# A change to a kernel

A Trainium2 kernel in raw Bass. Each change is traced through the code before it is run; then its result is given, and at the end why.

## The inputs

From the reference program:

~~~python
kernel_name = 'mk_prb_d1_jaxref_r8_0ee447'
~~~

The reference program's inputs, by name, type and shape:

~~~text
L0_attn_hidden_states: float32 [8, 256, 512]
L0_attn_Wq: float32 [4096, 512]
L0_attn_bq: float32 [4096]
L0_attn_Wk: float32 [1024, 512]
L0_attn_bk: float32 [1024]
L0_attn_Wv: float32 [1024, 512]
L0_attn_bv: float32 [1024]
L0_attn_Wo: float32 [512, 4096]
L0_attn_M: float32 [8, 128, 128]
L0_attn_z: float32 [8, 128]
L0_ffn_w: int8 [512, 512]
L0_ffn_w_scale: float32 [512, 512]
L0_ffn_b: float32 [512]
~~~

## The kernel

This version passes the check below. Parts that the changes do not touch are left out, as marked.

~~~python
from contextlib import ExitStack
import concourse.bass as bass
from concourse import mybir
F32 = mybir.dt.float32
F32R = mybir.dt.float32r
BF16 = mybir.dt.bfloat16
I8 = mybir.dt.int8
I32 = mybir.dt.int32
ALU = mybir.AluOpType
ACT = mybir.ActivationFunctionType
AX = mybir.AxisListType
LN_EPS = 1e-5
DEN_EPS = 1e-6
def retrieval_and_dense(nc, x_d, xT_d, WqT_d, bq_d, WoT_d, MT_d, z_d, w_d, wscale_d, b_d, out_d):
    P = 128
    T, _, HID = x_d.shape
    G, D = z_d.shape
    R, K, _, E = WqT_d.shape
# ... lines 19 to 28 stand in the diff
    with ExitStack() as ctx:
        def sb(name, shape, dt=F32):
            return ctx.enter_context(nc.sbuf_tensor(name, shape, dt))
        def bank(name):
            return ctx.enter_context(nc.psum_tensor(name, [P, 512], F32))
        def sem(name):
            return ctx.enter_context(nc.semaphore(name))
# ... lines 36 to 43 stand in the diff
        wd_lo = sb("wd_lo", [P, K, HID], F32R)
        P_hi = sb("P_hi", [P, G, HID], F32R)
        P_lo = sb("P_lo", [P, G, HID], F32R)
        Wo_sum = sb("Wo_sum", [P, 2, HID])
        MT = sb("MT", [P, G, D])
        bq_b = sb("bq_b", [P, E])
# ... lines 50 to 59 stand in the diff
        neg_half = sb("neg_half", [P, 1])
        stats = sb("stats", [P, 2, 6])
        meanvar = sb("meanvar", [P, T, 2])
        vareps = sb("vareps", [P, T])
        rstd = sb("rstd", [P, T])
        den = sb("den", [P, G])
        den_e = sb("den_e", [P, G])
        rden = sb("rden", [P, 2, G])
        warm_b = sb("warm_b", [P, HID], BF16)
# ... lines 69 to 86 stand in the diff
            return [attn_ps[(T - 1) % 2], q_ps[0]][c][:, 0:HID // 2]
        x_in = [sem(f"x_in{t}") for t in range(T)]
        xT_in = [sem(f"xT_in{t}") for t in range(T)]
        wq_in = [sem(f"wq_in{k}") for k in range(K)]
        stage_in = [sem(f"stage_in{s}") for s in range(SLOTS)]
        w_in, wscale_in, bq_in, z_in, b_in, M_in = (
            sem(n) for n in ("w_in", "wscale_in", "bq_in", "z_in", "b_in", "M_in"))
        warm_set = sem("warm_set")
        consts_set = sem("consts_set")
        stats_set = sem("stats_set")
        meanvar_ready = sem("meanvar_ready")
        vareps_ready = sem("vareps_ready")
        rstd_ready = sem("rstd_ready")
        mean_filled = sem("mean_filled")
        mean_copied = sem("mean_copied")
        xc_by_dve = sem("xc_by_dve")
        xc_by_pool = sem("xc_by_pool")
        xT_hi_ready = sem("xT_hi_ready")
        xT_lo_ready = sem("xT_lo_ready")
        wq_hi_ready = sem("wq_hi_ready")
        wq_lo_by_dve = sem("wq_lo_by_dve")
        wq_lo_by_pool = sem("wq_lo_by_pool")
        w_cast = sem("w_cast")
        wd_by_pool = sem("wd_by_pool")
        wd_by_dve = sem("wd_by_dve")
        wd_hi_ready = sem("wd_hi_ready")
        wd_lo_ready = sem("wd_lo_ready")
# ... lines 114 to 120 left out
        q_filled = sem("q_filled")
# ... lines 122 to 124 left out
        s_ready = sem("s_ready")
        sz_ready = sem("sz_ready")
        den_ready = sem("den_ready")
# ... lines 128 to 131 left out
        dense_filled = sem("dense_filled")
        dense_added = sem("dense_added")
# ... lines 134 to 143 left out
            else:
                eng.wait_ge(dve_pairs, DVE_HEADS.index(g) + 1)
        def wait_summed(eng, g):
            if g in POOL_HEADS:
                eng.wait_ge(pool_summed, POOL_HEADS.index(g) + 1)
            else:
# ... lines 150 to 167 stand in the diff
                        wait_pairs(sp, old)
                    else:
# ... lines 170 to 206 stand in the diff
                    wait_summed(sp, n // 2)
                load_x(t)
                load_xT(t)
                if t >= 10:
                    sp.wait_ge(attn_added, t - 9)
                    sp.dma_start(out_d[t - 10], x[:, t - 10, :]).then_inc(stored, 16)
            for t in range(T - 10, T - 1):
                sp.wait_ge(attn_added, t + 1)
                sp.dma_start(out_d[t], x[:, t, :]).then_inc(stored, 16)
            for c in range(2):
                cols = slice(c * HID // 2, (c + 1) * HID // 2)
                sp.wait_ge(attn_added, T + c)
                sp.dma_start(out_d[T - 1][:, cols], x[:, T - 1, cols]).then_inc(stored, 16)
            sp.wait_ge(stored, 16 * (T + 1))
        @block.gpsimd
        def _(pool):
            def rstd_of(t):
                pool.wait_ge(vareps_ready, t + 1)
                nc.gpsimd.tensor_tensor(rstd[:, t:t + 1], vareps[:, t:t + 1], neg_half[:], ALU.pow
                                        ).then_inc(rstd_ready, 1)
            def center(t):
                pool.wait_ge(mean_copied, t - 1)
                pool.wait_ge(xT_in[t], 16)
                nc.gpsimd.tensor_tensor(xT[:, t % XRING, :, :], xT[:, t % XRING, :, :],
# ... lines 231 to 243 stand in the diff
                first, second = stage(2 * g), stage(2 * g + 1)
                pool.wait_ge(stage_in[2 * g % SLOTS], 16 * (2 * g // SLOTS + 1))
                pool.wait_ge(stage_in[(2 * g + 1) % SLOTS], 16 * ((2 * g + 1) // SLOTS + 1))
                nc.gpsimd.tensor_tensor(first, first, second, ALU.add).then_inc(pool_pairs, 1)
                pool.wait_ge(pool_pairs, i + 1)
                if g >= 2:
                    pool.wait_ge(P_filled, g - 1)
                nc.gpsimd.tensor_tensor(Wo_sum[:, g % 2, :], first[:, :HID], first[:, HID:], ALU.add
                                        ).then_inc(pool_summed, 1)
# ... lines 253 to 260 stand in the diff
                    pool.wait_ge(b_in, 16)
                pool.wait_ge(dense_added, t + 1)
                nc.gpsimd.tensor_tensor(x[:, t, :], x[:, t, :], b_b[:], ALU.add).then_inc(b_added, 1)
            nc.gpsimd.memset(neg_half[:], -0.5).then_inc(consts_set, 1)
            nc.gpsimd.memset(ident[:], 0.0).then_inc(consts_set, 1)
# ... lines 266 to 310 stand in the diff
                act.wait_ge(mean_filled, t + 1)
                if t >= 4:
# ... lines 313 to 346 stand in the diff
            def copy_P_hi(g):
                act.wait_ge(P_filled, g + 1)
                nc.scalar.activation(P_hi[:, g, :], attn_ps[g % 2][:], ACT.Copy).then_inc(P_hi_ready, 1)
            def make_a(t):
                act.wait_ge(rden_ready, t + 1)
                act.wait_ge(sz_ready, 2 * t + 2)
                for g in range(G):
                    a_g = sbuf_s[:, t % SRING, g * D:(g + 1) * D]
                    last = nc.scalar.activation(a_g, a_g, ACT.Copy, scale=rden[:, t % 2, g:g + 1])
                last.then_inc(a_ready, 1)
            def copy_aT_hi(t):
                for h in range(2):
                    act.wait_ge(aT_filled, 2 * t + h + 1)
                    if t >= 2:
# ... lines 361 to 416 stand in the diff
        @block.vector
        def _(dve):
            def statistics(t):
                dve.wait_ge(x_in[t], 16)
                if t >= 2:
                    dve.wait_ge(meanvar_ready, t - 1)
                nc.vector.bn_stats(stats[:, t % 2, :], x[:, t, :]).then_inc(stats_set, 1)
            def mean_and_variance(t):
                dve.wait_ge(stats_set, t + 1)
                nc.vector.bn_aggr(meanvar[:, t, :], stats[:, t % 2, :]).then_inc(meanvar_ready, 1)
            def variance_eps(t):
                dve.wait_ge(meanvar_ready, t + 1)
                nc.vector.tensor_scalar_add(vareps[:, t:t + 1], meanvar[:, t, 1:2], LN_EPS).then_inc(vareps_ready, 1)
            def moments(t):
# ... lines 431 to 456 stand in the diff
                dve.wait_ge(wd_hi_ready, j + 1)
                nc.vector.tensor_tensor(wd_lo[:, ks, :], wd_raw[:, ks, :], wd_hi[:, ks, :].bitcast(F32), ALU.subtract
                                        ).then_inc(wd_lo_ready, 1)
            def sum_wo(g):
                i = DVE_HEADS.index(g)
                first, second = stage(2 * g), stage(2 * g + 1)
                dve.wait_ge(stage_in[2 * g % SLOTS], 16 * (2 * g // SLOTS + 1))
                dve.wait_ge(stage_in[(2 * g + 1) % SLOTS], 16 * ((2 * g + 1) // SLOTS + 1))
                nc.vector.tensor_tensor(first, first, second, ALU.add).then_inc(dve_pairs, 1)
                dve.wait_ge(dve_pairs, i + 1)
                if g >= 2:
                    dve.wait_ge(P_filled, g - 1)
                nc.vector.tensor_tensor(Wo_sum[:, g % 2, :], first[:, :HID], first[:, HID:], ALU.add
                                        ).then_inc(dve_summed, 1)
            def split_P_lo(g):
                dve.wait_ge(P_hi_ready, g + 1)
                nc.vector.tensor_tensor(P_lo[:, g, :], attn_ps[g % 2][:], P_hi[:, g, :].bitcast(F32), ALU.subtract
                                        ).then_inc(P_lo_ready, 1)
            def add_bias(t, h):
                if t == 0 and h == 0:
                    dve.wait_ge(bq_in, 16)
                if h == 0:
                    dve.wait_ge(rstd_ready, t + 1)
                    if t >= SRING:
                        dve.wait_ge(aT_filled, 2 * (t - SRING) + 2)
                dve.wait_ge(q_filled, 2 * t + h + 1)
                nc.vector.scalar_tensor_tensor(sbuf_s[:, t % SRING, halves(h)], q_bank(t, h)[:], rstd[:, t:t + 1],
                                               bq_b[:, halves(h)], ALU.mult, ALU.add).then_inc(q_biased, 1)
# ... lines 485 to 495 stand in the diff
                dve.wait_ge(den_e_ready, t + 1)
                if t >= 2:
                    dve.wait_ge(a_ready, t - 1)
# ... lines 499 to 505 stand in the diff
                    dve.wait_ge(aT_hi_ready, 2 * t + h + 1)
                    if t >= 2:
                        dve.wait_ge(attn_filled, t - 1)
                    gs = slice(h * GH, (h + 1) * GH)
                    nc.vector.tensor_tensor(aT_lo[:, t % 2, gs, :].rearrange("p g r -> p (g r)"), aT_ps[h][:],
                                            aT_hi[:, t % 2, gs, :].rearrange("p g r -> p (g r)").bitcast(F32),
                                            ALU.subtract).then_inc(aT_lo_ready, 1)
            def add_attn(t):
                dve.wait_ge(attn_filled, t + 1)
                dve.wait_ge(b_added, t + 1)
                nc.vector.tensor_tensor(x[:, t, :], attn_ps[t % 2][:], x[:, t, :], ALU.add).then_inc(attn_added, 1)
# ... lines 517 to 599 stand in the diff
                if t + 2 < T:
                    split_aT_lo(t + 2)
            for c in range(2):
                cols = slice(c * HID // 2, (c + 1) * HID // 2)
                dve.wait_ge(attn_filled, T + c)
                dve.wait_ge(b_added, T)
                nc.vector.tensor_tensor(x[:, T - 1, cols], last_attn_ps(c), x[:, T - 1, cols], ALU.add
                                        ).then_inc(attn_added, 1)
        @block.tensor
        def _(pe):
            def three_passes(out, x_hi, x_lo, w_hi, w_lo, start, stop):
                nc.tensor.matmul(out, x_hi, w_hi, start=start, stop=False)
                nc.tensor.matmul(out, x_hi, w_lo, start=False, stop=False)
                return nc.tensor.matmul(out, x_lo, w_hi, start=False, stop=stop)
# ... lines 614 to 639 stand in the diff
                if g == 0:
                    pe.wait_ge(M_in, 16)
                wait_summed(pe, g)
                if g < 2:
                    pe.wait_ge(q_biased, 3 + g)
                else:
                    pe.wait_ge(P_lo_ready, g - 1)
                nc.tensor.matmul(attn_ps[g % 2][:], MT[:, g, :], Wo_sum[:, g % 2, :], start=True, stop=True
                                 ).then_inc(P_filled, 1)
# ... lines 649 to 655 stand in the diff
                        last = nc.tensor.transpose(aT_ps[h][:, i * P:(i + 1) * P],
                                                   sbuf_s[:, t % SRING, g * D:(g + 1) * D], ident[:])
                    last.then_inc(aT_filled, 1)
            def product_attn(t):
                pe.wait_ge(P_lo_ready, G)
                if t >= 2:
                    pe.wait_ge(attn_added, t - 1)
                for g in range(G):
                    if g % GH == 0:
                        pe.wait_ge(aT_lo_ready, 2 * t + g // GH + 1)
                    last = three_passes(attn_ps[t % 2][:], aT_hi[:, t % 2, g, :], aT_lo[:, t % 2, g, :],
                                        P_hi[:, g, :], P_lo[:, g, :], g == 0, g == G - 1)
                last.then_inc(attn_filled, 1)
            pe.wait_ge(warm_set, 2)
            for i in range(3):
                nc.tensor.matmul(dense_ps[:], warm_r[:, 0:P], warm_r, start=True, stop=True)
            for i in range(4):
                nc.tensor.matmul(aT_ps[i % 2][:], warm_r[:, 0:P], warm_r, start=True, stop=True)
            for i in range(4):
# ... lines 675 to 728 stand in the diff
                product_attn(t)
                if t + 2 < T:
                    transpose_a(t + 2)
            for c in range(2):
                cols = slice(c * HID // 2, (c + 1) * HID // 2)
                for g in range(G):
                    if c == 0 and g % GH == 0:
                        pe.wait_ge(aT_lo_ready, 2 * (T - 1) + g // GH + 1)
                    if c == 0 and g == 0:
                        pe.wait_ge(attn_added, T - 2)
                    last = three_passes(last_attn_ps(c), aT_hi[:, (T - 1) % 2, g, :], aT_lo[:, (T - 1) % 2, g, :],
                                        P_hi[:, g, cols], P_lo[:, g, cols], g == 0, g == G - 1)
                last.then_inc(attn_filled, 1)
def kernel(**inputs):
# ... lines 743 to 747 left out
    laid_out = {
        "x": tiles,
        "xT": tiles.reshape(16, 128, 4, 128).transpose(0, 3, 2, 1).reshape(16, 128, 512),
# ... lines 751 to 770 left out
~~~

## The check

Each version is built for the chip and then run in the instruction-level simulator with its race detector on. The run must end, and the outputs must be finite and agree with the reference within bounds. A version can fail by a data race, a semaphore race, a deadlock, NaN or inf, wrong values, a read of memory that it has not written, or a refusal by the build. The simulator fills memory that was never written with NaN and refuses most reads of bytes that still belong to an earlier tile.

## Change 1, to the kernel above

~~~diff
--- before.py
+++ after.py
@@ -19,10 +19,12 @@
     HALF = E // 2
     GH = G // 2
     SLOTS = 6
+    OWN_SLOT = 3
     FIRST_ALIASED = T - 2 * (SLOTS - 1)
     LEAD = 5
-    SRING = 5
+    SRING = 6
     XRING = 4
+    HRING = 3
     POOL_HEADS = (0, 2, 4, 6)
     DVE_HEADS = (1, 3, 5, 7)
     assert P == D and HID == 512 and HALF == 512 and R == 4 and T == 16 and G == 8 and K == 4
@@ -36,8 +38,8 @@
         x = sb("x", [P, T, HID])
         stage_own = sb("stage_own", [P, 2 * HID])
         xT = sb("xT", [P, XRING, K, P])
-        xT_hi = sb("xT_hi", [P, 2, K, P], F32R)
-        xT_lo = sb("xT_lo", [P, 2, K, P], F32R)
+        xT_hi = sb("xT_hi", [P, HRING, K, P], F32R)
+        xT_lo = sb("xT_lo", [P, HRING, K, P], F32R)
         WqT_hi = sb("WqT_hi", [P, K, E], F32R)
         WqT_lo = sb("WqT_lo", [P, K, E], F32R)
         wd_hi = sb("wd_hi", [P, K, HID], F32R)
@@ -50,10 +52,9 @@
         z_b = sb("z_b", [P, E])
         b_b = sb("b_b", [P, HID])
         sbuf_s = sb("s", [P, SRING, E])
-        ebuf = sb("ebuf", [P, 2, E])
+        e_and_sz = sb("e_and_sz", [P, 2, E])
         aT_hi = sb("aT_hi", [P, 2, G, P], F32R)
         aT_lo = sb("aT_lo", [P, 2, G, P], F32R)
-        wd_raw = sb("wd_raw", [P, K, HID])
         w_words = sb("w_words", [P, K, HID // 4], I32)
         mean_b = sb("mean_b", [P, 2, P])
         ident = sb("ident", [P, P])
@@ -69,18 +70,27 @@
         warm_r = P_hi[:, 0, :]
         w_i8 = w_words[:].bitcast(I8)
         WqT_raw = sbuf_s[:, 0:K, :]
-        w_f32 = ebuf[:].rearrange("p r (a n) -> p (r a) n", n=HID)
+        ebuf = e_and_sz[:, 0, :]
+        szbuf = e_and_sz[:, 1, :]
+        w_f32 = e_and_sz[:].rearrange("p r (a n) -> p (r a) n", n=HID)
+        wd_raw = x[:, T - K:, :]
         def stage(n):
             s = n % SLOTS
-            if s == SLOTS - 1:
+            if s == OWN_SLOT:
                 return stage_own[:]
-            t = FIRST_ALIASED + 2 * s
+            t = FIRST_ALIASED + 2 * (s if s < OWN_SLOT else s - 1)
             return x[:, t:t + 2, :].rearrange("p t c -> p (t c)")
         q_ps = [bank("q0_ps"), bank("q1_ps")]
         dense_ps = bank("dense_ps")
         aT_ps = [bank("aT0_ps"), bank("aT1_ps")]
         attn_ps = [bank("attn0_ps"), bank("attn1_ps")]
         mean_ps = bank("mean_ps")
+        def last_piece_in(t):
+            i = (t - FIRST_ALIASED) // 2
+            s = i if i < OWN_SLOT else i + 1
+            return max(n for n in range(2 * G) if n % SLOTS == s)
+        def dense_bank(t):
+            return [dense_ps, aT_ps[0], aT_ps[1]][t] if t < 3 else dense_ps
         def q_bank(t, h):
             return attn_ps[h] if t == 1 else q_ps[h]
         def last_attn_ps(c):
@@ -150,18 +160,22 @@
                 eng.wait_ge(dve_summed, DVE_HEADS.index(g) + 1)
         def halves(h):
             return slice(h * HALF, (h + 1) * HALF)
+        def chunks(j):
+            return slice(j * K // 2, (j + 1) * K // 2)
         @block.sync
         def _(sp):
             def load_x(t):
                 sp.dma_start(x[:, t, :], x_d[t]).then_inc(x_in[t], 16)
             def load_xT(t):
                 if t >= XRING:
-                    sp.wait_ge(xT_lo_ready, t - XRING + 1)
+                    sp.wait_ge(xT_lo_ready, t - XRING + 2)
                 sp.dma_start(xT[:, t % XRING, :, :].rearrange("p k r -> p (k r)"), xT_d[t]).then_inc(xT_in[t], 16)
-            def load_wq(k):
-                sp.dma_start(WqT_raw[:, k, :], WqT_d[0, k]).then_inc(wq_in[k], 16)
+            def load_wq(k, cols):
+                sp.dma_start(WqT_raw[:, k, cols], WqT_d[0, k][:, cols]).then_inc(wq_in[k], 16)
             def load_wo(n):
                 g, j = n // 2, n % 2
+                if OWN_SLOT < n < SLOTS:
+                    sp.wait_ge(wd_lo_ready, 2)
                 if n >= SLOTS:
                     old = (n - SLOTS) // 2
                     if n % 2 == 1:
@@ -170,37 +184,37 @@
                         wait_summed(sp, old)
                 sp.dma_start(stage(n), WoT_d[g][:, j * 2 * HID:(j + 1) * 2 * HID]).then_inc(stage_in[n % SLOTS], 16)
             load_x(0)
+            load_wq(0, halves(0))
             load_xT(0)
-            load_wq(0)
+            load_wq(0, halves(1))
+            load_wq(1, slice(0, E))
             load_x(1)
             load_xT(1)
-            for k in range(1, K):
-                load_wq(k)
+            load_wq(2, slice(0, E))
+            load_x(2)
+            load_xT(2)
+            load_wq(3, slice(0, E))
             sp.dma_start(w_words[:], w_d).then_inc(w_in, 16)
             sp.dma_start(wd_raw[:], wscale_d).then_inc(wscale_in, 16)
+            load_x(3)
+            load_xT(3)
             sp.dma_start(bq_b[:], bq_d.unsqueeze(0).to_broadcast([P, E])).then_inc(bq_in, 16)
-            load_x(2)
-            load_xT(2)
+            load_wo(0)
+            load_wo(1)
             sp.dma_start(MT[:], MT_d).then_inc(M_in, 16)
+            load_wo(2)
+            load_wo(3)
             sp.dma_start(z_b[:].rearrange("p (g d) -> p g d", g=G),
                          z_d.unsqueeze(0).to_broadcast([P, G, D])).then_inc(z_in, 16)
-            load_wo(0)
-            load_wo(1)
-            sp.dma_start(b_b[:], b_d.unsqueeze(0).to_broadcast([P, HID])).then_inc(b_in, 16)
-            load_x(3)
-            load_xT(3)
-            for n in range(2, 6):
-                load_wo(n)
             load_x(4)
             load_xT(4)
-            for n in range(6, 12):
-                load_wo(n)
+            sp.dma_start(b_b[:], b_d.unsqueeze(0).to_broadcast([P, HID])).then_inc(b_in, 16)
             load_x(5)
             load_xT(5)
-            for n in range(12, 16):
+            for n in range(4, 16):
                 load_wo(n)
             for t in range(6, T):
-                n = max(n for n in range(2 * G) if n % SLOTS == (t - FIRST_ALIASED) // 2)
+                n = last_piece_in(t)
                 if n % 2 == 1:
                     wait_pairs(sp, n // 2)
                 else:
@@ -231,13 +245,13 @@
                                         mean_b[:, t % 2, :].unsqueeze(1).to_broadcast([P, K, P]), ALU.subtract
                                         ).then_inc(xc_by_pool, 1)
             def split_wq_lo(k):
-                pool.wait_ge(wq_hi_ready, k + 2)
-                nc.gpsimd.tensor_tensor(WqT_lo[:, k, :], WqT_raw[:, k, :], WqT_hi[:, k, :].bitcast(F32), ALU.subtract
-                                        ).then_inc(wq_lo_by_pool, 1)
+                pool.wait_ge(wq_hi_ready, 2 * k + 2)
+                nc.gpsimd.tensor_tensor(WqT_lo[:, k, HALF:], WqT_raw[:, k, HALF:], WqT_hi[:, k, HALF:].bitcast(F32),
+                                        ALU.subtract).then_inc(wq_lo_by_pool, 1)
             def scale_w():
                 pool.wait_ge(wscale_in, 16)
-                pool.wait_ge(w_cast, 1)
-                nc.gpsimd.tensor_tensor(wd_raw[:, :K // 2, :], w_f32[:, :K // 2, :], wd_raw[:, :K // 2, :], ALU.mult
+                pool.wait_ge(w_cast, 2)
+                nc.gpsimd.tensor_tensor(wd_raw[:, K // 2:, :], w_f32[:, K // 2:, :], wd_raw[:, K // 2:, :], ALU.mult
                                         ).then_inc(wd_by_pool, 1)
             def sum_wo(g):
                 i = POOL_HEADS.index(g)
@@ -253,8 +267,12 @@
             def times_z(t, h):
                 if t == 0 and h == 0:
                     pool.wait_ge(z_in, 16)
+                if t == 0:
+                    pool.wait_ge(wd_by_pool, 1)
+                else:
+                    pool.wait_ge(den_ready, t)
                 pool.wait_ge(s_ready, 2 * t + h + 1)
-                nc.gpsimd.tensor_tensor(ebuf[:, t % 2, halves(h)], sbuf_s[:, t % SRING, halves(h)],
+                nc.gpsimd.tensor_tensor(szbuf[:, halves(h)], sbuf_s[:, t % SRING, halves(h)],
                                         z_b[:, halves(h)], ALU.mult).then_inc(sz_ready, 1)
             def add_b(t):
                 if t == 0:
@@ -266,45 +284,51 @@
             pool.wait_ge(consts_set, 2)
             nc.gpsimd.affine_select(out=ident[:], in_=ident[:], compare_op=ALU.not_equal, fill=1.0,
                                     base=0, pattern=[[-1, P]], channel_multiplier=1).then_inc(consts_set, 1)
+            rstd_of(0)
+            split_wq_lo(0)
             split_wq_lo(1)
-            rstd_of(0)
             rstd_of(1)
+            split_wq_lo(2)
+            rstd_of(2)
             split_wq_lo(3)
+            center(2)
             scale_w()
-            center(2)
-            rstd_of(2)
+            rstd_of(3)
             sum_wo(0)
+            center(3)
             times_z(0, 0)
+            rstd_of(4)
+            center(4)
             times_z(0, 1)
+            rstd_of(5)
             add_b(0)
-            center(3)
             sum_wo(2)
             times_z(1, 0)
             times_z(1, 1)
             add_b(1)
-            rstd_of(3)
-            center(4)
+            sum_wo(4)
+            add_b(2)
+            center(5)
             times_z(2, 0)
-            sum_wo(4)
+            sum_wo(6)
             times_z(2, 1)
-            add_b(2)
-            rstd_of(4)
-            sum_wo(6)
+            add_b(3)
+            add_b(4)
+            rstd_of(6)
             times_z(3, 0)
+            center(6)
             times_z(3, 1)
-            add_b(3)
-            rstd_of(5)
-            center(5)
-            times_z(4, 0)
-            times_z(4, 1)
-            add_b(4)
             for t in range(LEAD, T):
-                if t + 1 < T:
-                    rstd_of(t + 1)
-                    center(t + 1)
-                times_z(t, 0)
-                times_z(t, 1)
-                add_b(t)
+                times_z(t - 1, 0)
+                times_z(t - 1, 1)
+                if t + 2 < T:
+                    rstd_of(t + 2)
+                    center(t + 2)
+                if t > LEAD:
+                    add_b(t - 1)
+            times_z(T - 1, 0)
+            times_z(T - 1, 1)
+            add_b(T - 1)
         @block.scalar
         def _(act):
             def copy_mean(t):
@@ -313,34 +337,36 @@
                     act.wait_ge(xc_by_pool, t - 3)
                 nc.scalar.activation(mean_b[:, t % 2, :], mean_ps[:, 0:P], ACT.Copy
                                      ).then_inc(mean_copied, 1)
+            def copy_first_xT_hi(j):
+                act.wait_ge(xc_by_dve, j + 1)
+                nc.scalar.activation(xT_hi[:, 0, chunks(j), :], xT[:, 0, chunks(j), :], ACT.Copy
+                                     ).then_inc(xT_hi_ready, 1)
             def copy_xT_hi(t):
-                if t < 2:
-                    act.wait_ge(xc_by_dve, t + 1)
+                if t == 1:
+                    act.wait_ge(xc_by_dve, 3)
                 else:
                     act.wait_ge(xc_by_pool, t - 1)
-                    act.wait_ge(dense_filled, t - 1)
-                nc.scalar.activation(xT_hi[:, t % 2, :, :], xT[:, t % XRING, :, :], ACT.Copy
+                    if t >= HRING:
+                        act.wait_ge(dense_filled, t - HRING + 1)
+                nc.scalar.activation(xT_hi[:, t % HRING, :, :], xT[:, t % XRING, :, :], ACT.Copy
                                      ).then_inc(xT_hi_ready, 1)
-            def copy_wq_hi(k, cols):
-                act.wait_ge(wq_in[k], 16)
+            def copy_wq_hi(k, h):
+                cols = halves(h)
+                act.wait_ge(wq_in[k], 16 * (h + 1) if k == 0 else 16)
                 nc.scalar.activation(WqT_hi[:, k, cols], WqT_raw[:, k, cols], ACT.Copy).then_inc(wq_hi_ready, 1)
-            def cast_w():
+            def cast_w(j):
                 act.wait_ge(w_in, 16)
-                for j in range(2):
-                    ks = slice(j * K // 2, (j + 1) * K // 2)
-                    nc.scalar.activation(w_f32[:, ks, :], w_i8[:, ks, :], ACT.Copy).then_inc(w_cast, 1)
-            def copy_wd_hi():
-                for j in range(2):
-                    ks = slice(j * K // 2, (j + 1) * K // 2)
-                    act.wait_ge([wd_by_pool, wd_by_dve][j], 1)
-                    nc.scalar.activation(wd_hi[:, ks, :], wd_raw[:, ks, :], ACT.Copy).then_inc(wd_hi_ready, 1)
+                nc.scalar.activation(w_f32[:, chunks(j), :], w_i8[:, chunks(j), :], ACT.Copy).then_inc(w_cast, 1)
+            def copy_wd_hi(j):
+                act.wait_ge([wd_by_dve, wd_by_pool][j], 1)
+                nc.scalar.activation(wd_hi[:, chunks(j), :], wd_raw[:, chunks(j), :], ACT.Copy).then_inc(wd_hi_ready, 1)
             def exp_of(t, h):
                 act.wait_ge(q_biased, 2 * t + h + 1)
-                if t < 2:
-                    act.wait_ge([wd_by_pool, wd_by_dve][t], 1)
+                if t == 0:
+                    act.wait_ge(wd_by_dve, 1)
                 else:
-                    act.wait_ge(den_ready, t - 1)
-                e = ebuf[:, t % 2, halves(h)]
+                    act.wait_ge(s_ready, 2 * t - 1 + h)
+                e = ebuf[:, halves(h)]
                 nc.scalar.activation(e, sbuf_s[:, t % SRING, halves(h)], ACT.Relu, scale=-1.0).then_inc(qneg_ready, 1)
                 act.wait_ge(qneg_ready, 2 * t + h + 1)
                 nc.scalar.activation(e, e, ACT.Exp, scale=-1.0).then_inc(exp_ready, 1)
@@ -361,56 +387,62 @@
                         act.wait_ge(attn_filled, t - 1)
                     nc.scalar.activation(aT_hi[:, t % 2, h * GH:(h + 1) * GH, :].rearrange("p g r -> p (g r)"),
                                          aT_ps[h][:], ACT.Copy).then_inc(aT_hi_ready, 1)
-            copy_wq_hi(0, halves(0))
-            copy_xT_hi(0)
-            copy_wq_hi(0, halves(1))
+            copy_wq_hi(0, 0)
+            copy_wq_hi(0, 1)
+            copy_first_xT_hi(0)
+            copy_first_xT_hi(1)
+            copy_wq_hi(1, 0)
+            copy_wq_hi(1, 1)
+            copy_wq_hi(2, 0)
             copy_xT_hi(1)
-            for k in range(1, K):
-                copy_wq_hi(k, slice(0, E))
-            cast_w()
+            copy_wq_hi(2, 1)
+            copy_wq_hi(3, 0)
+            copy_wq_hi(3, 1)
             copy_mean(2)
-            copy_wd_hi()
+            cast_w(0)
+            cast_w(1)
+            copy_xT_hi(2)
+            copy_wd_hi(0)
+            copy_wd_hi(1)
             exp_of(0, 0)
             exp_of(0, 1)
+            copy_mean(3)
             exp_of(1, 0)
             exp_of(1, 1)
-            copy_xT_hi(2)
-            make_a(0)
-            copy_mean(3)
-            copy_P_hi(0)
+            copy_mean(4)
             copy_xT_hi(3)
             exp_of(2, 0)
+            copy_xT_hi(4)
+            exp_of(2, 1)
+            make_a(0)
+            copy_P_hi(0)
+            exp_of(3, 0)
             copy_P_hi(1)
+            exp_of(3, 1)
+            copy_mean(5)
+            copy_P_hi(2)
             make_a(1)
-            exp_of(2, 1)
-            copy_P_hi(2)
-            copy_mean(4)
-            exp_of(3, 0)
             copy_P_hi(3)
-            exp_of(3, 1)
-            make_a(2)
-            copy_xT_hi(4)
+            copy_xT_hi(5)
+            exp_of(4, 0)
             copy_P_hi(4)
-            exp_of(4, 0)
+            exp_of(4, 1)
             copy_P_hi(5)
-            copy_mean(5)
-            exp_of(4, 1)
-            make_a(3)
-            copy_xT_hi(5)
             copy_aT_hi(0)
             copy_P_hi(6)
             copy_P_hi(7)
-            copy_aT_hi(1)
+            copy_mean(6)
+            make_a(2)
             for t in range(LEAD, T):
-                if t > LEAD:
-                    copy_aT_hi(t - 4)
-                if t + 1 < T:
-                    copy_mean(t + 1)
-                exp_of(t, 0)
+                copy_aT_hi(t - 4)
                 if t + 1 < T:
                     copy_xT_hi(t + 1)
+                exp_of(t, 0)
                 exp_of(t, 1)
-                make_a(t - 1)
+                if t + 2 < T:
+                    copy_mean(t + 2)
+                make_a(t - 2)
+            make_a(T - 2)
             make_a(T - 1)
             for t in range(T - 4, T):
                 copy_aT_hi(t)
@@ -431,26 +463,36 @@
                 statistics(t)
                 mean_and_variance(t)
                 variance_eps(t)
-            def center(t):
-                dve.wait_ge(mean_filled, t + 1)
-                dve.wait_ge(xT_in[t], 16)
-                nc.vector.tensor_tensor(xT[:, t % XRING, :, :], xT[:, t % XRING, :, :],
+            def center_first(j):
+                dve.wait_ge(mean_filled, 1)
+                dve.wait_ge(xT_in[0], 16)
+                nc.vector.tensor_tensor(xT[:, 0, chunks(j), :], xT[:, 0, chunks(j), :],
+                                        mean_ps[:, 0:P].unsqueeze(1).to_broadcast([P, K // 2, P]),
+                                        ALU.subtract).then_inc(xc_by_dve, 1)
+            def center_second():
+                dve.wait_ge(mean_filled, 2)
+                dve.wait_ge(xT_in[1], 16)
+                nc.vector.tensor_tensor(xT[:, 1, :, :], xT[:, 1, :, :],
                                         mean_ps[:, 0:P].unsqueeze(1).to_broadcast([P, K, P]),
                                         ALU.subtract).then_inc(xc_by_dve, 1)
+            def split_first_xT_lo(j):
+                dve.wait_ge(xT_hi_ready, j + 1)
+                nc.vector.tensor_tensor(xT_lo[:, 0, chunks(j), :], xT[:, 0, chunks(j), :],
+                                        xT_hi[:, 0, chunks(j), :].bitcast(F32), ALU.subtract).then_inc(xT_lo_ready, 1)
             def split_xT_lo(t):
-                dve.wait_ge(xT_hi_ready, t + 1)
-                if t >= 2:
-                    dve.wait_ge(dense_filled, t - 1)
-                nc.vector.tensor_tensor(xT_lo[:, t % 2, :, :], xT[:, t % XRING, :, :],
-                                        xT_hi[:, t % 2, :, :].bitcast(F32), ALU.subtract).then_inc(xT_lo_ready, 1)
-            def split_wq_lo(k, cols, hi_by):
-                dve.wait_ge(wq_hi_ready, hi_by)
-                nc.vector.tensor_tensor(WqT_lo[:, k, cols], WqT_raw[:, k, cols], WqT_hi[:, k, cols].bitcast(F32),
+                dve.wait_ge(xT_hi_ready, t + 2)
+                if t >= HRING:
+                    dve.wait_ge(dense_filled, t - HRING + 1)
+                nc.vector.tensor_tensor(xT_lo[:, t % HRING, :, :], xT[:, t % XRING, :, :],
+                                        xT_hi[:, t % HRING, :, :].bitcast(F32), ALU.subtract).then_inc(xT_lo_ready, 1)
+            def split_wq_lo(k):
+                dve.wait_ge(wq_hi_ready, 2 * k + 1)
+                nc.vector.tensor_tensor(WqT_lo[:, k, :HALF], WqT_raw[:, k, :HALF], WqT_hi[:, k, :HALF].bitcast(F32),
                                         ALU.subtract).then_inc(wq_lo_by_dve, 1)
             def scale_w():
                 dve.wait_ge(wscale_in, 16)
-                dve.wait_ge(w_cast, 2)
-                nc.vector.tensor_tensor(wd_raw[:, K // 2:, :], w_f32[:, K // 2:, :], wd_raw[:, K // 2:, :], ALU.mult
+                dve.wait_ge(w_cast, 1)
+                nc.vector.tensor_tensor(wd_raw[:, :K // 2, :], w_f32[:, :K // 2, :], wd_raw[:, :K // 2, :], ALU.mult
                                         ).then_inc(wd_by_dve, 1)
             def split_wd_lo(j):
                 ks = slice(j * K // 2, (j + 1) * K // 2)
@@ -485,11 +527,11 @@
             def make_s(t, h):
                 s = sbuf_s[:, t % SRING, halves(h)]
                 dve.wait_ge(exp_ready, 2 * t + h + 1)
-                nc.vector.scalar_tensor_tensor(s, s, 0.0, ebuf[:, t % 2, halves(h)], ALU.max, ALU.add
+                nc.vector.scalar_tensor_tensor(s, s, 0.0, ebuf[:, halves(h)], ALU.max, ALU.add
                                                ).then_inc(s_ready, 1)
             def denominator(t):
                 dve.wait_ge(sz_ready, 2 * t + 2)
-                nc.vector.reduce_sum(den[:], ebuf[:, t % 2, :].rearrange("p (g d) -> p g d", g=G), AX.X
+                nc.vector.reduce_sum(den[:], szbuf.rearrange("p (g d) -> p g d", g=G), AX.X
                                      ).then_inc(den_ready, 1)
                 dve.wait_ge(den_ready, t + 1)
                 nc.vector.tensor_scalar_add(den_e[:], den[:], DEN_EPS).then_inc(den_e_ready, 1)
@@ -499,7 +541,7 @@
                 nc.vector.reciprocal(rden[:, t % 2, :], den_e[:]).then_inc(rden_ready, 1)
             def add_dense(t):
                 dve.wait_ge(dense_filled, t + 1)
-                nc.vector.scalar_tensor_tensor(x[:, t, :], dense_ps[:], rstd[:, t:t + 1], x[:, t, :],
+                nc.vector.scalar_tensor_tensor(x[:, t, :], dense_bank(t)[:], rstd[:, t:t + 1], x[:, t, :],
                                                ALU.mult, ALU.add).then_inc(dense_added, 1)
             def split_aT_lo(t):
                 for h in range(2):
@@ -517,83 +559,86 @@
             nc.vector.memset(warm_r.bitcast(F32), 0.0).then_inc(warm_set, 1)
             nc.vector.memset(warm_b[:], 0.0).then_inc(warm_set, 1)
             moments(0)
-            center(0)
-            split_wq_lo(0, halves(0), 1)
-            split_xT_lo(0)
-            split_wq_lo(0, halves(1), 2)
+            split_wq_lo(0)
+            center_first(0)
+            center_first(1)
+            split_first_xT_lo(0)
+            split_first_xT_lo(1)
             moments(1)
-            center(1)
+            split_wq_lo(1)
+            center_second()
+            split_wq_lo(2)
             split_xT_lo(1)
-            split_wq_lo(2, slice(0, E), 4)
             moments(2)
+            split_wq_lo(3)
             scale_w()
+            split_xT_lo(2)
+            moments(3)
+            add_bias(0, 0)
+            add_bias(0, 1)
             split_wd_lo(0)
             split_wd_lo(1)
-            add_bias(0, 0)
-            add_bias(0, 1)
             add_bias(1, 0)
+            add_bias(1, 1)
+            add_bias(2, 0)
             make_s(0, 0)
-            add_bias(1, 1)
             make_s(0, 1)
-            split_xT_lo(2)
+            moments(4)
+            add_bias(2, 1)
+            sum_wo(1)
             add_dense(0)
-            moments(3)
+            split_xT_lo(3)
+            moments(5)
+            make_s(1, 0)
+            add_dense(1)
+            make_s(1, 1)
+            split_xT_lo(4)
+            make_s(2, 0)
+            add_dense(2)
             denominator(0)
-            make_s(1, 0)
-            make_s(1, 1)
-            sum_wo(1)
-            add_dense(1)
+            sum_wo(3)
+            add_bias(3, 0)
+            make_s(2, 1)
             split_P_lo(0)
+            make_s(3, 0)
+            add_bias(3, 1)
+            split_P_lo(1)
+            make_s(3, 1)
             denominator(1)
-            split_xT_lo(3)
-            add_bias(2, 0)
-            split_P_lo(1)
-            add_bias(2, 1)
-            sum_wo(3)
-            moments(4)
-            make_s(2, 0)
+            add_dense(3)
+            sum_wo(5)
             split_P_lo(2)
-            make_s(2, 1)
-            add_dense(2)
-            add_bias(3, 0)
+            add_bias(4, 0)
+            split_xT_lo(5)
             split_P_lo(3)
+            add_bias(4, 1)
+            sum_wo(7)
+            make_s(4, 0)
+            split_P_lo(4)
+            make_s(4, 1)
+            add_dense(4)
+            split_P_lo(5)
+            split_aT_lo(0)
             denominator(2)
-            add_bias(3, 1)
-            make_s(3, 0)
-            sum_wo(5)
-            make_s(3, 1)
-            split_xT_lo(4)
-            moments(5)
-            add_dense(3)
-            split_P_lo(4)
-            denominator(3)
-            add_bias(4, 0)
-            sum_wo(7)
-            split_P_lo(5)
-            add_bias(4, 1)
-            make_s(4, 0)
-            make_s(4, 1)
-            split_xT_lo(5)
-            add_dense(4)
-            split_aT_lo(0)
             split_P_lo(6)
             split_P_lo(7)
-            split_aT_lo(1)
-            denominator(4)
+            moments(6)
             for t in range(LEAD, T):
-                if t > LEAD:
-                    split_aT_lo(t - 4)
+                split_aT_lo(t - 4)
+                if t + 1 < T:
+                    split_xT_lo(t + 1)
                 add_bias(t, 0)
-                if t + 1 < T:
-                    moments(t + 1)
+                if t == LEAD:
+                    denominator(t - 2)
+                if t + 2 < T:
+                    moments(t + 2)
                 add_bias(t, 1)
                 make_s(t, 0)
                 make_s(t, 1)
-                if t + 1 < T:
-                    split_xT_lo(t + 1)
+                denominator(t - 1)
                 add_dense(t)
-                denominator(t)
                 add_attn(t - LEAD)
+            denominator(T - 1)
             split_aT_lo(T - 4)
             for t in range(T - LEAD, T - 1):
                 add_attn(t)
@@ -614,26 +659,44 @@
             def spread_mean(t):
                 pe.wait_ge(meanvar_ready, t + 1)
                 if 1 <= t <= 2:
-                    pe.wait_ge(xc_by_dve, t)
+                    pe.wait_ge(xc_by_dve, t + 1)
                 elif t >= 3:
                     pe.wait_ge(mean_copied, t - 2)
                 nc.tensor.transpose(mean_ps[:, 0:P], meanvar[:, t, 0:1].to_broadcast([P, P]), ident[:]).then_inc(mean_filled, 1)
             def q_chunk(t, h, k):
-                return three_passes(q_bank(t, h)[:], xT_hi[:, t % 2, k, :], xT_lo[:, t % 2, k, :],
+                return three_passes(q_bank(t, h)[:], xT_hi[:, t % HRING, k, :], xT_lo[:, t % HRING, k, :],
                                     WqT_hi[:, k, halves(h)], WqT_lo[:, k, halves(h)], k == 0, k == K - 1)
+            def hi_hi(t, h, k):
+                if t == 1 and k == 0:
+                    pe.wait_ge(xT_hi_ready, 3)
+                elif t == 0:
+                    pe.wait_ge(xT_hi_ready, 1 + k // 2)
+                    pe.wait_ge(wq_hi_ready, 2 * k + h + 1)
+                nc.tensor.matmul(q_bank(t, h)[:], xT_hi[:, t, k, :], WqT_hi[:, k, halves(h)], start=k == 0, stop=False)
+            def lo_hi(t, h, k):
+                if t == 1 and k == 0:
+                    pe.wait_ge(xT_lo_ready, 3)
+                elif t == 0:
+                    pe.wait_ge(xT_lo_ready, 1 + k // 2)
+                nc.tensor.matmul(q_bank(t, h)[:], xT_lo[:, t, k, :], WqT_hi[:, k, halves(h)], start=False, stop=False)
+            def hi_lo(t, h, k):
+                if t == 0:
+                    pe.wait_ge([wq_lo_by_dve, wq_lo_by_pool][h], k + 1)
+                return nc.tensor.matmul(q_bank(t, h)[:], xT_hi[:, t, k, :], WqT_lo[:, k, halves(h)], start=False,
+                                        stop=k == K - 1)
             def product_q(t, h):
-                pe.wait_ge(xT_lo_ready, t + 1)
+                pe.wait_ge(xT_lo_ready, t + 2)
                 pe.wait_ge(q_biased, h + 1 if t == 2 else 2 * t - 1 + h)
                 for k in range(K):
                     last = q_chunk(t, h, k)
                 last.then_inc(q_filled, 1)
             def product_dense(t):
-                if t >= 1:
-                    pe.wait_ge(dense_added, t)
+                if t >= 3:
+                    pe.wait_ge(dense_added, 1 if t == 3 else t)
                 for k in range(K):
                     if t == 0:
                         pe.wait_ge(wd_lo_ready, 2 * k // K + 1)
-                    last = three_passes(dense_ps[:], xT_hi[:, t % 2, k, :], xT_lo[:, t % 2, k, :],
+                    last = three_passes(dense_bank(t)[:], xT_hi[:, t % HRING, k, :], xT_lo[:, t % HRING, k, :],
                                         wd_hi[:, k, :], wd_lo[:, k, :], k == 0, k == K - 1)
                 last.then_inc(dense_filled, 1)
             def product_P(g):
@@ -649,7 +712,9 @@
             def transpose_a(t):
                 pe.wait_ge(a_ready, t + 1)
                 for h in range(2):
-                    if t >= 1:
+                    if t == 0:
+                        pe.wait_ge(dense_added, 2 + h)
+                    else:
                         pe.wait_ge(aT_lo_ready, 2 * t - 1 + h)
                     for i in range(GH):
                         g = h * GH + i
@@ -675,54 +740,73 @@
                 nc.tensor.matmul(dense_ps[:], warm_b[:, 0:P], warm_b[:], start=True, stop=True)
             pe.wait_ge(consts_set, 3)
             spread_mean(0)
-            for k in range(K):
-                for t in range(2):
-                    if k == 0 and t == 1:
-                        spread_mean(1)
-                    if k == 0:
-                        pe.wait_ge(xT_lo_ready, t + 1)
-                    for h in range(2):
-                        if t == 0:
-                            if k == 0:
-                                pe.wait_ge(wq_lo_by_dve, h + 1)
-                            elif k == 2:
-                                pe.wait_ge(wq_lo_by_dve, 3)
-                            else:
-                                pe.wait_ge(wq_lo_by_pool, (k + 1) // 2)
-                        last = q_chunk(t, h, k)
-                        if k == K - 1:
-                            last.then_inc(q_filled, 1)
+            for i in range(5):
+                nc.tensor.matmul(dense_ps[:], warm_b[:, 0:P], warm_b[:], start=True, stop=True)
+            hi_hi(0, 0, 0)
+            hi_lo(0, 0, 0)
+            hi_hi(0, 1, 0)
+            lo_hi(0, 0, 0)
+            lo_hi(0, 1, 0)
+            hi_lo(0, 1, 0)
+            hi_hi(0, 0, 1)
+            hi_hi(0, 1, 1)
+            lo_hi(0, 0, 1)
+            lo_hi(0, 1, 1)
+            spread_mean(1)
+            hi_lo(0, 0, 1)
+            hi_lo(0, 1, 1)
+            hi_hi(0, 0, 2)
+            lo_hi(0, 0, 2)
+            for k in range(2):
+                for h in range(2):
+                    hi_hi(1, h, k)
+                    hi_lo(1, h, k)
+                    lo_hi(1, h, k)
             spread_mean(2)
+            hi_lo(0, 0, 2)
+            hi_hi(0, 1, 2)
+            lo_hi(0, 1, 2)
+            hi_lo(0, 1, 2)
+            for h in range(2):
+                hi_hi(1, h, 2)
+                lo_hi(1, h, 2)
+                hi_lo(1, h, 2)
+            for t in range(2):
+                for h in range(2):
+                    hi_hi(t, h, 3)
+                    lo_hi(t, h, 3)
+                    hi_lo(t, h, 3).then_inc(q_filled, 1)
+            product_q(2, 0)
+            spread_mean(3)
+            product_q(2, 1)
             product_dense(0)
+            spread_mean(4)
             product_dense(1)
-            spread_mean(3)
-            product_q(2, 0)
+            product_dense(2)
+            product_q(3, 0)
             product_P(0)
-            product_q(2, 1)
+            product_q(3, 1)
             product_P(1)
-            product_dense(2)
+            product_dense(3)
+            spread_mean(5)
             product_P(2)
-            spread_mean(4)
-            product_q(3, 0)
+            product_q(4, 0)
             product_P(3)
-            product_q(3, 1)
-            product_dense(3)
+            product_q(4, 1)
             product_P(4)
-            spread_mean(5)
-            product_q(4, 0)
+            product_dense(4)
             product_P(5)
-            product_q(4, 1)
             transpose_a(0)
-            product_dense(4)
             product_P(6)
             product_P(7)
             transpose_a(1)
+            spread_mean(6)
             for t in range(LEAD, T):
                 product_q(t, 0)
-                if t + 1 < T:
-                    spread_mean(t + 1)
                 product_q(t, 1)
                 product_dense(t)
+                if t + 2 < T:
+                    spread_mean(t + 2)
                 product_attn(t - LEAD)
                 transpose_a(t - 3)
             for t in range(T - LEAD, T - 1):
~~~

### Trace

1. Hunks in order.
- Constants: OWN_SLOT=3, SRING 5→6, HRING=3.
- `xT_hi`/`xT_lo` go from 2 to 3 slots. `ebuf` becomes `e_and_sz`, and `wd_raw` becomes a view of `x[:, 12:16]`.
- `stage` mapping, `last_piece_in`, and `dense_bank` (dense_ps, aT0, aT1 for t=0,1,2).
- SP: load order, a wait on wd_lo_ready for pieces 4 and 5, xT_lo_ready offset by one, and `load_wq(k, cols)` with wq_in[0] used by two DMAs.
- Pool: half-column `split_wq_lo`, second half in `scale_w`, `times_z` into `szbuf`, new order.
- ACT: chunked first xT_hi, halved wq copies, split casts, `exp_of` waits on s_ready.
- DVE: chunked centre and split, new waits and order.
- PE: `hi_hi`/`lo_hi`/`hi_lo`, dense banks, transpose waits, new order.

2. Space per partition: `wd_raw` frees 4·512·4 = 8192 bytes. The extra s slot adds 4096, and the extra xT_hi and xT_lo slots add 2048 each, 8192 in all. The net is zero.

3. Does the `wd_raw` alias meet a stage piece? Slots 0,1,2 are x[6:8], x[8:10], x[10:12]; slot 3 is `stage_own`; slots 4 and 5 are x[12:14], x[14:16]. Pieces 4 and 5 wait `wd_lo_ready, 2`. `split_wd_lo` itself waits for wd_hi_ready, so the scale, hi and lo reads are over. Closed. `last_piece_in` gives 12, 13, 14, 10, 11 for the five pairs of tiles, the right final users.

4. `w_f32` over `e_and_sz`: with E=1024, chunks(0) is `ebuf` and chunks(1) is `szbuf`. DVE reads chunks(0) and `exp_of(0)` waits `wd_by_dve, 1`. Pool reads chunks(1) and `times_z(0)` waits `wd_by_pool, 1`. Later, `exp_of(t,h)` waits s_ready 2t-1+h, exactly `make_s(t-1,h)`: 1 and 2 for t=1, 9 and 10 for t=5, 29 and 30 for t=15. `times_z(t)` waits den_ready t, the reduce of tile t-1. Both closed.

5. xT rings. xT_lo_ready now counts two for tile 0, so tile u is complete at u+2. `load_xT(4)` waits 2, `load_xT(5)` waits 3, `load_xT(15)` waits 13: tiles 0, 1 and 11, correct. With HRING=3, writing tile 3 waits dense_filled 1, tile 8 waits 6, tile 15 waits 13. PE issues the q products of the old tile before its dense product, and the Trainium skill's TensorE page states that matmuls complete in program order. Closed.

6. Mean bank: `spread_mean(1)` waits xc_by_dve 2 (both chunks of tile 0), `spread_mean(2)` waits 3, and `spread_mean(3)` waits mean_copied 1. No overlap.

7. Early PE products. wq_hi_ready order on ACT is (0,0),(0,1),(1,0)…(3,1), which matches 2k+h+1. DVE needs 2k+1, Pool 2k+2. For t=1, `hi_lo(1,h,k)` has no wait, but `hi_lo(0,h,k)` precedes it for every k: k=0,1 before the pair loop, k=2 before the second loop, k=3 through t=0 first. q_filled rises in the order (0,0),(0,1),(1,0),(1,1). Accumulation starts only in `hi_hi` at k=0 and only once per bank.

8. Does `add_bias(0,0)` overwrite unread `WqT_raw`? It writes slot 0, half 0, last read by ACT and by DVE for k=0, both done before q_filled reaches 1. Pool's half of k=0 is covered by q_filled 2 for half 1. Closed.

9. Dense banks: tiles 0,1,2 use three banks, so only t=3 waits, on dense_added 1. t=4 waits 4. `transpose_a(0)` waits dense_added 2 for aT0 and 3 for aT1. Closed.

10. Deadlock? Hand run. DVE `add_bias(2,0)` needs q(2,0), which needs xT_lo_ready 4 and q_biased 1, both earlier. `sum_wo(3)` needs P_filled 2, hence q(3,1), needing q_biased 6 = `add_bias(2,1)`, earlier. `sum_wo(5)` needs P(3), needing P_lo_ready 2 and summed 3, earlier. `sum_wo(7)` needs P(5), needing P_lo_ready 4, and `split_P_lo(3)` stands before it. First loop trip t=5: `split_xT_lo(6)` needs `center(6)`, after `times_z(3,0)`, which needs den_ready 3; `denominator(2)` is already issued. `denominator(3)` at t=5 needs sz_ready 8, from `times_z(3,1)`, issued before Pool's loop. A middle trip, t=10: `denominator(9)` needs a_ready 8 = `make_a(7)`, issued at ACT's trip 9. At the tail, `denominator(15)` needs a_ready 14 = `make_a(13)`, issued at trip 15. No cycle found.

11. Now `wq_in[0]`. SP issues `load_wq(0, halves(0))`, `load_xT(0)`, `load_wq(0, halves(1))` with no wait between. Both W loads run `.then_inc(wq_in[k], 16)` on wq_in[0]. ACT's `copy_wq_hi(0, 0)` does `act.wait_ge(wq_in[k], 16 * (h + 1) if k == 0 else 16)`, that is ≥16, while the total is 32. Does anything make the first 16 belong to the first half? Both are issued on SP, but the Trainium skill's DMA page states that completion is not FIFO per issuing engine, and that two DMAs in flight sharing one semaphore can fill each other's count.

12. Following that: the wait for 16 can be met by increments of the half-1 load, while half 0 of `WqT_raw[:, 0]` is not landed. `copy_wq_hi(0, 0)` then reads `WqT_raw[:, 0, 0:512]`. No other wait covers it, since ACT has nothing before this copy. The h=1 wait at 32 is sound. Do other semaphores share this? stage_in reuses a slot only after the previous piece's sum, which waited on it; x_in and xT_in are per tile; `stored` is waited on only at its final total. Only wq_in[0] has two loads in flight with an intermediate wait.

13. Weighing: aliases, rings, banks and orders close. What remains is a wait at 16 that either of two unordered DMAs can satisfy, near the very start of the run. It exists on every schedule as an ambiguity on the semaphore, and the matching read race is its consequence. The forecast is a semaphore race on wq_in[0].

Verdict before the run: it fails with a semaphore race (chance of passing: 12 in 100).

### Result

The version failed with a semaphore race.

~~~text
SemaphoreRace: Activation (I-429) waits for semaphore $132 wq_in0 >= 16, which can be met by SP (I-53) (incremented it to 16) and also by SP (I-55) (incremented it to 32): on hardware the wait may pass after either.
~~~

## Trying a fix

Steps 11 and 12 found this fault: semaphore $132 `wq_in0` is raised to 16 by SP (I-53) and to 32 by SP (I-55), and Activation (I-429) waits for 16. The second half needs a completion semaphore of its own; an SP wait would serialize the loads.

~~~diff
--- before.py
+++ after.py
@@ -98,5 +98,5 @@
         x_in = [sem(f"x_in{t}") for t in range(T)]
         xT_in = [sem(f"xT_in{t}") for t in range(T)]
-        wq_in = [sem(f"wq_in{k}") for k in range(K)]
+        wq_in = [sem(f"wq_in{k}") for k in range(K + 1)]
         stage_in = [sem(f"stage_in{s}") for s in range(SLOTS)]
         w_in, wscale_in, bq_in, z_in, b_in, M_in = (
@@ -187,5 +187,5 @@
             load_wq(0, halves(0))
             load_xT(0)
-            load_wq(0, halves(1))
+            sp.dma_start(WqT_raw[:, 0, halves(1)], WqT_d[0, 0][:, halves(1)]).then_inc(wq_in[K], 16)
             load_wq(1, slice(0, E))
             load_x(1)
@@ -353,5 +353,5 @@
             def copy_wq_hi(k, h):
                 cols = halves(h)
-                act.wait_ge(wq_in[k], 16 * (h + 1) if k == 0 else 16)
+                act.wait_ge(wq_in[K if k == 0 and h == 1 else k], 16)
                 nc.scalar.activation(WqT_hi[:, k, cols], WqT_raw[:, k, cols], ACT.Copy).then_inc(wq_hi_ready, 1)
             def cast_w(j):
~~~

Each `wq_in` semaphore now counts one load, so a wait for 16 names one DMA. `copy_wq_hi(0, 0)` waits on entry 0 and `copy_wq_hi(0, 1)` on entry K; the order of `wq_hi_ready` is unchanged. The price is one more semaphore, and no SBUF. The first stop may have hidden a later fault in the reordered queues or the aliases, but the waits recounted around the startup and the rings close, so passing is likely. Chance of passing: 82 in 100.

The patched version passed the check.

The pass confirms that a completion semaphore per half cures the fault for the checked run; the patched version was not run on a chip. SP still issues both half loads with no wait between them, so their overlap and the change's load order stay. The three edits ran together, so no one of them is proven alone.

## Why change 1 failed

When two DMAs count on one semaphore, an increment that a `>=` wait does not count is safe only when it is ordered after the wait or after the increments that the wait counted. The second half's increments are ordered after neither: by the Trainium skill's DMA page, completion is not FIFO per issuing engine. Before the change, each `wq_in[k]` served one load. A chip can be harmed: ACT may copy part of `WqT_raw[:, 0, 0:512]` before it lands. The page reports such stale data on trn2.

The trace in hindsight. The forecast was right, and steps 11 and 12 decided it. The result settles the question that step 11 asked. The patched version passed with the aliases, rings, dense banks and queue orders unchanged, so the check found no fault in those parts, in the simulator only. The data race that step 12 derives was not reported separately. Step 12's word on `stage_in` rested partly on left-out lines, since the opening of `wait_pairs` is not printed.

To carry over. When a change lets two DMAs count on one semaphore, as by splitting a load, check every wait below the combined total: a wait for 16 out of 32 does not say which DMA landed, even when one queue issued both, unless the second DMA's increments are ordered after the wait or after the first DMA's increments.
